# A change to a kernel

A Trainium2 kernel in raw Bass. Each change is traced through the code before it is run; then its result is given, and at the end why.

## The inputs

From the reference program:

~~~python
kernel_name = 'mk_macaron_d2_jaxref_r8_d09a91'
~~~

The reference program's inputs, by name, type and shape:

~~~text
L0_attn_x: float32 [2, 1024, 128]
L0_attn_W_Q: float32 [128, 128]
L0_attn_W_K: float32 [128, 128]
L0_attn_W_V: float32 [128, 128]
L0_attn_W_O: float32 [128, 128]
L0_ffn_Wg: float32 [128, 8]
L0_ffn_W_in: float32 [8, 128, 512]
L0_ffn_W_out: float32 [8, 256, 128]
L1_attn_ln1_g: float32 [128]
L1_attn_ln1_b: float32 [128]
L1_attn_in_W: float32 [128, 256]
L1_attn_in_b: float32 [256]
L1_attn_dw_W: float32 [128, 1, 3]
L1_attn_dw_b: float32 [128]
L1_attn_dt_W: float32 [128, 128]
L1_attn_dt_b: float32 [128]
L1_attn_b_W: float32 [128, 128]
L1_attn_b_b: float32 [128]
L1_attn_c_W: float32 [128, 128]
L1_attn_c_b: float32 [128]
L1_attn_a_log: float32 [128]
L1_attn_d_skip: float32 [128]
L1_attn_out_W: float32 [128, 128]
L1_attn_out_b: float32 [128]
L1_attn_ln2_g: float32 [128]
L1_attn_ln2_b: float32 [128]
L1_attn_f1_W: float32 [128, 256]
L1_attn_f1_b: float32 [256]
L1_attn_f2_W: float32 [256, 128]
L1_attn_f2_b: float32 [128]
L1_ffn_w_ln1: float32 [128]
L1_ffn_Wq: float32 [128, 1024]
L1_ffn_Wkva: float32 [128, 48]
L1_ffn_Wkvb: float32 [16, 512]
L1_ffn_Wo: float32 [1024, 128]
L1_ffn_w_ln2: float32 [128]
L1_ffn_Wgate: float32 [128, 8]
L1_ffn_expert_bias: float32 [8]
L1_ffn_Wg: float32 [8, 128, 64]
L1_ffn_Wu: float32 [8, 128, 64]
L1_ffn_Wd: float32 [8, 64, 128]
L1_ffn_sWg: float32 [1, 128, 64]
L1_ffn_sWu: float32 [1, 128, 64]
L1_ffn_sWd: float32 [1, 64, 128]
~~~

## The kernel

This version passes the check below. Parts that the changes do not touch are left out, as marked.

~~~python
from contextlib import ExitStack
import numpy as np
import concourse.bass as bass
from concourse import mybir
F32 = mybir.dt.float32
F16 = mybir.dt.float16
BF16 = mybir.dt.bfloat16
ALU = mybir.AluOpType
ACT = mybir.ActivationFunctionType
AX = mybir.AxisListType
P = 128
B, S, D = 2, 1024, 128
T = B * S
TT = 512
NT = T // TT
NTT = T // P
H = 16
QUAD = 4
NQ = H // QUAD
NN = B * NQ
KT = S // P
HD0 = D // H
E = 8
F0 = 256
CAP = -(-2 * T * 5 // (E * 4))
ROPE, NOPE, LAT = 32, 32, 16
I1 = 64
EPS = 1e-5
BIG = 1e30
CROW = 96
STEPS = KT * QUAD
SLOPE_PIECES = 3
UNITS = []
# ... lines 34 to 41 left out
def ring_plan(tail, ahead, build):
    plan = []
# ... lines 44 to 47 left out
                 enumerate((h, k) for h in range(2) for k in ("rope", "swap"))]
        plan += [(6 + 6 * h, "lat", h) for h in range(2)]
    if ahead:
        first, last = 5, 26
        plan += [(first + i * (last - first) // len(UNITS), "unit", u) for i, u in enumerate(UNITS)]
        plan.append((28, "turn", 0))
    return [p for _, p in sorted(enumerate(plan), key=lambda e: (e[1][0], e[0]))]
def build_program(nc, a, out):
    with ExitStack() as ctx:
        def sb(name, shape, dt=F32):
            return ctx.enter_context(nc.sbuf_tensor(name, shape, dt))
        def sem(name):
            return ctx.enter_context(nc.semaphore(name))
        XT = sb("XT", [P, T])
        XN = sb("XN", [P, T])
        YA = sb("YA", [P, T])
        QS = sb("QS", [P, H, S], F16)
        KS = sb("KS", [P, H, S], F16)
        PR = sb("PR", [P, 2, QUAD, S])
        VS = sb("VS", [P, KT, QUAD, 32])
        OS = sb("OS", [P, S])
        ON = sb("ON", [P, S])
        RD = sb("RD", [P, KT * QUAD])
        RX = sb("RX", [P, S])
        HL = sb("HL", [P, 4, T], F16)
        WM = sb("WM", [P, 6144])
        QSf = QS[:, :, :].rearrange("p h s -> p (h s)").bitcast(F32)
# ... lines 75 to 78 left out
        at = [0]
# ... lines 80 to 98 left out
        colp = sb("colp", [P, 20])
# ... lines 100 to 105 left out
        identb = sb("identb", [P, P], BF16)
        maskqk = sb("maskqk", [P, P], BF16)
        maskkq = sb("maskkq", [P, P], BF16)
        lower = sb("lower", [P, P], BF16)
        onesb = sb("onesb", [P, P], BF16)
        sel0 = sb("sel0", [P, P])
        sel1 = sb("sel1", [P, P])
        desc = sb("desc", [P, E])
        epsc = sb("epsc", [P, 4])
        BM = sb("BM", [P, 2, QUAD, KT])
        M4 = sb("M4", [P, QUAD * KT])
        CT = sb("CT", [QUAD * KT, P], F16)
        rt = PRf[:, 5120:7680].rearrange("p (n c) -> p n c", n=10)
        ohb = sb("ohb", [P, 256], BF16)
        gT = sb("gT", [P, P])
        def pr_part(o, n):
            return PRf[:, o:o + n]
        NSQ = pr_part(0, 2048).rearrange("p (a t) -> p a t", a=NT)
        NRS = pr_part(2048, 4096).rearrange("p (a b t) -> p a b t", a=NT, b=2)
        GB = pr_part(0, 8192).rearrange("p (a e t) -> p a e t", a=2, e=E)
        HLf = HL[:, :, :].rearrange("p a t -> p (a t)").bitcast(F32)
        GE = HLf[:, 0:1024].rearrange("p (a t) -> p a t", a=2)
        HID = HLf[:, 1024:2560].rearrange("p (a t) -> p a t", a=3)
        XS = HLf[:, 2560:3584].rearrange("p (a t) -> p a t", a=2)
        HGL = HLf[:, 2560:4096].rearrange("p (a t) -> p a t", a=3)
        KH, KL = OS[:, :].bitcast(F16), ON[:, :].bitcast(F16)
        V0 = YA[:, :].rearrange("p (i c) -> p i c", i=NTT)
        VL = sb("VL", [P, NTT, LAT])
        BT = sb("BT", [P, 4, TT])
        XP = QSf[:, 0:2 * (S + 2)].rearrange("p (b s) -> p b s", b=B)
        MX = QSf[:, 2560:2560 + T]
        SG = QSf[:, 5120:5120 + T]
        DTm = KSf[:, 0:T]
        BTm = KSf[:, T:2 * T]
        CTm = KSf[:, 2 * T:3 * T]
        DEC = KSf[:, 3 * T:4 * T]
        ST_ = pr_part(5120, T)
        TMP = BT[:, :, :]
        F1 = OS[:, :].rearrange("p (a t) -> p a t", a=2)
        w_inp = sb("w_inp", [P, 2, P])
        w_dbc = sb("w_dbc", [P, 3, P])
        w_outp = sb("w_outp", [P, P])
        w_f1 = sb("w_f1", [P, 2, P])
        w_f2 = sb("w_f2", [P, 2, P])
        ps = [ctx.enter_context(nc.psum_tensor(f"ps{i}", [P, 2, TT], F32)) for i in range(4)]
        def bank(i):
            return ps[i // 2][:, i % 2, :]
        RING = (4, 5)
        OUTP = ps[3]
        gate_d = [nc.dram_tensor(f"gates{k}", (E, T), F32, kind="Internal").ap() for k in range(4)]
        parts_d = nc.dram_tensor("parts", (B, 4, P, S), F16, kind="Internal").ap()
        s_x0 = sem("s_x0")
        s_w = sem("s_w")
        s_wm = sem("s_wm")
        s_wl = sem("s_wl")
        s_const = sem("s_const")
# ... lines 162 to 165 left out
        s_mean, s_xc, s_sq, s_var = sem("s_mean"), sem("s_xc"), sem("s_sq"), sem("s_var")
        s_rs, s_xn, s_lg, s_va = sem("s_rs"), sem("s_xn"), sem("s_lg"), sem("s_va")
        s_rpe, s_rdv, s_rac = sem("s_rpe"), sem("s_rdv"), sem("s_rac")
        s_gw, s_gb, s_xs = sem("s_gw"), sem("s_gb"), sem("s_xs")
        s_ag, s_ge, s_hid, s_out = sem("s_ag"), sem("s_ge"), sem("s_hid"), sem("s_out")
        s_hg = sem("s_hg")
        s_zero = sem("s_zero")
# ... lines 173 to 190 left out
        s_sp, s_sa, s_sd, s_so = sem("s_sp"), sem("s_sa"), sem("s_sd"), sem("s_so")
# ... lines 192 to 198 left out
            def up(self, ins):
                ins.then_inc(self.s, 1)
                self.n = self.n + 1
            def wait(self):
                self.eng.wait_ge(self.s, self.n)
            def link(self, ins):
                self.up(ins)
                self.wait()
# ... lines 207 to 209 left out
        def tsl(t, n=TT):
            return bass.ds(t * n, n)
        def sp_load(sp):
# ... lines 213 to 227 left out
            for dst, src in ((wqn, a["wqn"]), (wkb, a["wkb"]), (won, a["won"])):
                sp.dma_start(dst, src).then_inc(s_wc, 16)
        N_WFIRST = 16 * 13
        def load_moe_weights(sp):
            sp.dma_start(w_in, a["W_in"].rearrange("e p f -> p e f")).then_inc(s_wm, 16)
            sp.dma_start(w_out, a["W_out"].rearrange("e (c p) o -> p e c o", p=P)).then_inc(s_wm, 16)
        N_CONST = 12
        def pool_const(pool):
            ch = Chain(pool, s_pool)
            for m in (identf, sel0, sel1):
                ch.up(pool.memset(m[:, :], 0.0))
            for m in (identb, maskqk, maskkq):
                ch.up(pool.memset(m[:, :], 0.0))
            ch.up(pool.memset(lower[:, :], 1.0))
            ch.wait()
            for m in (identf, identb):
                pool.affine_select(out=m[:, :], in_=m[:, :], compare_op=ALU.not_equal, fill=1.0, base=0,
                                   pattern=[[-1, P]], channel_multiplier=1).then_inc(s_const, 1)
            pool.affine_select(out=maskqk[:, :], in_=maskqk[:, :], compare_op=ALU.is_ge, fill=-BIG, base=0,
                               pattern=[[-1, P]], channel_multiplier=1).then_inc(s_const, 1)
            pool.affine_select(out=maskkq[:, :], in_=maskkq[:, :], compare_op=ALU.is_ge, fill=-BIG, base=0,
                               pattern=[[1, P]], channel_multiplier=-1).then_inc(s_const, 1)
            pool.affine_select(out=lower[:, :], in_=lower[:, :], compare_op=ALU.is_gt, fill=0.0, base=0,
                               pattern=[[1, P]], channel_multiplier=-1).then_inc(s_const, 1)
            for m, r in ((sel0, HD0), (sel1, LAT)):
                pool.affine_select(out=m[:, :].rearrange("p (j c) -> p j c", j=QUAD),
                                   in_=m[:, :].rearrange("p (j c) -> p j c", j=QUAD),
                                   compare_op=ALU.not_equal, fill=1.0, base=-r,
                                   pattern=[[-32, QUAD], [0, 32]], channel_multiplier=1).then_inc(s_const, 1)
            pool.memset(onesb[:, :], 1.0).then_inc(s_const, 1)
            pool.memset(mean_w[:, :], 1.0 / D).then_inc(s_const, 1)
            pool.memset(ones1[:, :], 1.0).then_inc(s_const, 1)
            pool.memset(BM[:, :, :, :], -3e38).then_inc(s_const, 1)
            for e in range(E):
                ins = pool.memset(desc[:, e:e + 1], float(E - e))
            pool.memset(epsc[:, 0:1], EPS)
            ins = pool.memset(epsc[:, 1:2], EPS * EPS)
            ins.then_inc(s_const, 1)
# ... lines 266 to 277 left out
        def norm_src(mode):
            return YA if mode in ("rms", "ln2") else XT
# ... lines 280 to 314 left out
        def act_norm(act, k, mode, ch):
# ... lines 316 to 325 left out
            for t in range(NT):
                act.wait_ge(s_va, 4 * k + t + 1)
                if n == 2:
                    ch.wait()
                act.activation(NRS[:, t, 0:n, :], NRS[:, t, 0:n, :], ACT.Exp, scale=-0.5).then_inc(s_rs, 1)
        def pe_router(pe, r, kn, w, bias, cap):
            pe.wait_ge(s_xn, 4 * (kn + 1))
            for i in range(NTT):
                o = bank(0)[:, i * E:(i + 1) * E]
                ins = pe.matmul(o, XN[:, i * P:(i + 1) * P], w, start=True, stop=not bias)
                if bias:
                    ins = pe.matmul(o, ones1[0:1, :], brow[0:1, :], start=False, stop=True)
            ins.then_inc(s_rpe, 1)
            if cap:
                pe.wait_ge(s_rdv, 3 * r + 2)
                pe.matmul(bank(1)[:, 0:256], lower[:, :], ohb[:, :], start=True, stop=True)
                pe.matmul(bank(2)[:, 0:256], onesb[:, :], ohb[:, :], start=True, stop=True).then_inc(s_rpe, 1)
            pe.wait_ge(s_rdv, 3 * r + 3)
            ins = pe.transpose(bank(3)[:, 0:P], rt[:, 0, 0:P], identf[:, :])
            ins.then_inc(s_rpe, 1 if cap else 2)
        def act_router(act, r):
            act.wait_ge(s_rdv, 3 * r + 1)
            act.activation(rt[:, 1, 0:P], rt[:, 0, 0:P], ACT.Exp).then_inc(s_rac, 1)
        def dve_router(dve, r, cap, ch):
            def v3(i, o=0):
                return rt[:, i, o:o + P].rearrange("p (i e) -> p i e", e=E)
            def over_e(x):
                return x.unsqueeze(2).to_broadcast([P, NTT, E])
            m = [rt[:, 9, 16 * q:16 * q + 16] for q in range(8)]
            dve.wait_ge(s_rpe, 3 * r + 1)
            lg = bank(0)[:, 0:P].rearrange("p (i e) -> p i e", e=E)
            ch.link(dve.tensor_reduce(m[0], lg, AX.X, ALU.max))
            dve.tensor_tensor(v3(0), lg, over_e(m[0]), ALU.subtract).then_inc(s_rdv, 1)
            dve.wait_ge(s_rac, r + 1)
            ch.link(dve.tensor_reduce(m[1], v3(1), AX.X, ALU.add))
            ch.link(dve.reciprocal(m[2], m[1]))
            ch.link(dve.tensor_tensor(v3(2), v3(1), over_e(m[2]), ALU.mult))
            def best(p, w, oh):
                ch.link(dve.tensor_reduce(m[3], p, AX.X, ALU.max))
                ch.link(dve.tensor_tensor(w, p, over_e(m[3]), ALU.is_equal))
                ch.link(dve.tensor_tensor(w, w, desc[:, :].unsqueeze(1).to_broadcast([P, NTT, E]), ALU.mult))
                ch.link(dve.tensor_reduce(m[4], w, AX.X, ALU.max))
                ch.link(dve.tensor_tensor(oh, w, over_e(m[4]), ALU.is_equal))
            best(v3(2), v3(3), v3(4, 0))
            ch.link(dve.scalar_tensor_tensor(out=v3(5), in0=v3(4, 0), scalar=-2.0, in1=v3(2),
                                             op0=ALU.mult, op1=ALU.add))
            best(v3(5), v3(3), v3(4, P))
            oh = rt[:, 4, :]
            if cap:
                dve.tensor_copy(ohb[:, :], oh).then_inc(s_rdv, 1)
                dve.wait_ge(s_rpe, 3 * r + 2)
                ch.link(dve.tensor_copy(rt[:, 5, :], bank(2)[:, 0:256]))
                src = 5
                for step, dst in ((8, 6), (16, 7), (32, 6), (64, 7), (128, 6)):
                    ch.up(dve.tensor_copy(rt[:, dst, 0:step], rt[:, src, 0:step]))
                    ch.link(dve.tensor_tensor(rt[:, dst, step:256], rt[:, src, step:256],
                                              rt[:, src, 0:256 - step], ALU.add))
                    src = dst
                ch.link(dve.tensor_tensor(rt[:, 7, :], rt[:, 6, :], rt[:, 5, :], ALU.subtract))
                ch.link(dve.tensor_tensor(rt[:, 7, :], rt[:, 7, :], bank(1)[:, 0:256], ALU.add))
                ch.link(dve.scalar_tensor_tensor(out=rt[:, 8, :], in0=rt[:, 7, :], scalar=float(CAP), in1=oh,
                                                 op0=ALU.is_lt, op1=ALU.mult))
                kept = rt[:, 8, :]
            else:
                ch.up(dve.tensor_copy(rt[:, 8, 0:8], oh[:, 0:8]))
                dve.tensor_copy(ohb[:, 0:8], oh[:, 0:8]).then_inc(s_rdv, 1)
                kept = oh
            ch.wait()
            ch.link(dve.tensor_tensor(rt[:, 5, 0:P], kept[:, 0:P], kept[:, P:256], ALU.add))
            ch.link(dve.tensor_tensor(v3(5), v3(5), v3(2), ALU.mult))
            ch.link(dve.tensor_reduce(m[5], v3(5), AX.X, ALU.add))
            if cap:
                ch.link(dve.tensor_scalar(m[5], m[5], 1e-9, None, ALU.max))
            ch.link(dve.reciprocal(m[6], m[5]))
            dve.tensor_tensor(rt[:, 0, 0:P].rearrange("p (e i) -> p i e", e=E), v3(5), over_e(m[6]),
                              ALU.mult).then_inc(s_rdv, 1)
            dve.wait_ge(s_rpe, 3 * r + 3)
            dve.tensor_copy(gT[:, :], bank(3)[:, 0:P]).then_inc(s_hg, 1)
        def sp_gates(sp, r, halves):
            sp.wait_ge(s_hg, r + 1)
            sp.dma_start(gate_d[r].rearrange("e (i t) -> (e i) t", t=P), gT[:, :]).then_inc(s_gw, 16)
            sp.wait_ge(s_gw, 16 * (r + 1))
            for t in range(NT):
                if t >= 2:
                    sp.wait_ge(s_xs, 4 * r + t - 1)
                if halves:
                    for h in range(2):
                        src = gate_d[r].rearrange("(g h) t -> h g t", h=2)[h:h + 1, :, t * TT:(t + 1) * TT]
                        sp.dma_start(GB[64 * h:64 * h + 64, t % 2, 0:4, :],
                                     src.to_broadcast([64, 4, TT])).then_inc(s_gb, 16)
                else:
                    src = gate_d[r].unsqueeze(0)[:, :, t * TT:(t + 1) * TT]
                    sp.dma_start(GB[:, t % 2, :, :], src.to_broadcast([P, E, TT])).then_inc(s_gb, 32)
                sp.wait_ge(s_gb, 32 * (4 * r + t + 1))
        ST0 = 2 * E
        ST1 = 5
        def ag_base(r):
            return (0, NT * ST0, 2 * NT * ST0, 2 * NT * ST0 + NT * ST1)[r]
        def pairbank(u, g):
            return bank(2 + 2 * (u % 3) + g)
        XSB = (0, NT * E, 2 * NT * E, 2 * NT * E)
        s_xg = sem("s_xg")
        def pool_moe0(pool, r):
            for t in range(NT):
                pool.wait_ge(s_gb, 32 * (4 * r + t + 1))
                for e in range(E):
                    n = t * E + e
                    if n >= 2:
                        pool.wait_ge(s_ag, ag_base(r) + 2 * (n - 1))
                    ins = pool.tensor_tensor(XS[:, n % 2, :], XN[:, tsl(t)], GB[:, t % 2, e, :], ALU.mult)
                    ins.then_inc(s_xg, 1)
                    if r == 0 and E <= n < E + H:
                        if n == E:
                            pool.wait_ge(s_compd, 2)
                        pool.memset(QS[:, n - E, :].bitcast(F32), 0.0).then_inc(s_zero, 1)
                pool.wait_ge(s_xg, XSB[r] + (t + 1) * E)
                pool.memset(epsc[:, 3:4], 0.0).then_inc(s_xs, 1)
# ... lines 443 to 486 left out
        def rows1(g):
            return P if g < 4 else I1
# ... lines 489 to 519 left out
        def hgl_base(r):
            return (r - 2) * NT * ST1
# ... lines 522 to 538 left out
        def pool_moe1(pool, r):
            base = ag_base(r)
            for u in range(NT * ST1):
                t, g = u // ST1, u % ST1
                n = rows1(g)
                if g == 0:
                    pool.wait_ge(s_gb, 32 * (4 * r + t + 1))
                pool.wait_ge(s_hgl, hgl_base(r) + u + 1)
                if u >= 3:
                    pool.wait_ge(s_out, base + u - 2)
                if g < 4:
                    pool.tensor_tensor(HID[:, u % 3, :], HGL[:, u % 3, :], GB[:, t % 2, g, :],
                                       ALU.mult).then_inc(s_hid, 1)
                else:
                    pool.tensor_copy(HID[0:n, u % 3, :], HGL[0:n, u % 3, :]).then_inc(s_hid, 1)
                if g == 4:
                    pool.wait_ge(s_hid, base + u + 1)
                    pool.memset(epsc[:, 3:4], 0.0).then_inc(s_xs, 1)
# ... lines 557 to 561 left out
        def quad_builds(m):
            return [(kind, m, h) for h in range(2) for kind in ("rope", "swap", "lat")]
        PROLOGUE = ([("qk", w, 2 * b_ + t) for b_ in range(B) for w in range(2) for t in range(2)]
# ... lines 565 to 571 left out
        TAIL = [("den", 0)] + [("spread", h) for h in range(2)] + [("proj", h) for h in range(2)]
# ... lines 573 to 602 left out
        STK = (6 * 16, 4 * 16)
# ... lines 604 to 879 left out
        KDMA = 16 * 6
        ZERO = (2 * H + 3, 2 * H + 3 + 3, 2 * H + 3 + 6)
        def pool_attn_setup(pool, k):
            if k:
                pool.wait_ge(s_xup, setup_after[k])
                pool.memset(KS[:, B:2 * B, :].rearrange("p h s -> p (h s)").bitcast(F32), 0.0).then_inc(s_zero, 1)
                pool.wait_ge(s_zero, ZERO[k] - 2)
                pool.memset(KS[CROW:CROW + 1, 0:B, :].rearrange("p h s -> p (h s)"), -1.0).then_inc(s_zero, 1)
                pool.wait_ge(s_zero, ZERO[k] - 1)
                pool.memset(VS[:, :, :, LAT:LAT + 1].rearrange("p a j c -> p (a j) c"), 1.0).then_inc(s_zero, 1)
                pool.wait_ge(s_zero, ZERO[k])
                return
            for h in range(H):
                pool.memset(KS[:, h, :].bitcast(F32), 0.0).then_inc(s_zero, 1)
            pool.memset(VS[:, :, :, :].rearrange("p a j c -> p (a j c)"), 0.0).then_inc(s_zero, 1)
            pool.wait_ge(s_zero, H + 1)
            pool.memset(KS[CROW:CROW + 1, :, :].rearrange("p h s -> p (h s)"), -1.0).then_inc(s_zero, 1)
            pool.wait_ge(s_zero, H + 2)
            pool.memset(VS[:, :, :, HD0:HD0 + 1].rearrange("p a j c -> p (a j) c"), 1.0).then_inc(s_zero, 1)
# ... lines 899 to 1079 left out
        N_WL = 16 * 10
# ... lines 1081 to 1092 left out
            act.copy(w_lat[:, :, :].rearrange("p g m -> p (g m)"), bank(6)).then_inc(s_compd, 1)
            act.wait_ge(s_comp, 2)
            act.copy(wo1[:, :, :].rearrange("p g m -> p (g m)"), bank(7)).then_inc(s_compd, 1)
        def pe_scan(pe, kn):
            for t in range(NT):
                if t == 0:
                    pe.wait_ge(s_xn, 4 * (kn + 1))
                else:
                    pe.wait_ge(s_sa, 2 * t)
                pe.matmul(bank(0), w_inp[:, 0, :], XN[:, tsl(t)], start=True, stop=True)
                pe.matmul(bank(1), w_inp[:, 1, :], XN[:, tsl(t)], start=True, stop=True).then_inc(s_sp, 1)
            for t in range(NT):
                pe.wait_ge(s_sd, 1 + t // 2)
                if t:
                    pe.wait_ge(s_so, t)
                for w in range(3):
                    ins = pe.matmul(bank(2 + w), w_dbc[:, w, :], MX[:, tsl(t)], start=True, stop=True)
                ins.then_inc(s_sp, 1)
            for t in range(NT):
                pe.wait_ge(s_sd, 3 + t // 2)
                if t >= 2:
                    pe.wait_ge(s_ya, 4 + t - 1)
                pe.matmul(bank(5 + t % 2), w_outp[:, :], DTm[:, tsl(t)], start=True, stop=True).then_inc(s_sp, 1)
        def act_scan(act, ch):
            for t in range(NT):
                b_, o = divmod(t * TT, S)
                act.wait_ge(s_sp, t + 1)
                act.activation(XP[:, b_, 1 + o:1 + o + TT], bank(0), ACT.Identity,
                               bias=colp[:, C_INB0:C_INB0 + 1]).then_inc(s_sa, 1)
                act.activation(SG[:, tsl(t)], bank(1), ACT.Sigmoid, bias=colp[:, C_INB1:C_INB1 + 1]).then_inc(s_sa, 1)
            ch.link(act.activation(colw[:, 2:3], colp[:, C_A:C_A + 1], ACT.Exp))
            ch.link(act.mul(colw[:, 3:4], colw[:, 2:3], -1.0))
            for t in range(NT):
                act.wait_ge(s_sp, NT + t + 1)
                ch.up(act.activation(BTm[:, tsl(t)], bank(3), ACT.Tanh, bias=colp[:, C_BB:C_BB + 1]))
                ch.up(act.activation(CTm[:, tsl(t)], bank(4), ACT.Tanh, bias=colp[:, C_CB:C_CB + 1]))
                ch.link(act.activation(DEC[:, tsl(t)], bank(2), ACT.Abs, bias=colp[:, C_DTB:C_DTB + 1]))
                ch.link(act.activation(DEC[:, tsl(t)], DEC[:, tsl(t)], ACT.Exp, scale=-1.0))
                act.activation(DEC[:, tsl(t)], DEC[:, tsl(t)], ACT.Ln, bias=1.0).then_inc(s_sa, 1)
            for t in range(NT):
                act.wait_ge(s_so, t + 1)
                act.activation(DEC[:, tsl(t)], DTm[:, tsl(t)], ACT.Exp, scale=colw[:, 3:4]).then_inc(s_sa, 1)
        def dve_scan(dve, kn, ch):
            def col(c):
                return colp[:, c:c + 1]
            dve.wait_ge(s_xn, 4 * (kn + 1))
            for b_ in range(B):
                ch.up(dve.memset(XP[:, b_, 0:1], 0.0))
                ch.up(dve.memset(XP[:, b_, S + 1:S + 2], 0.0))
            for b_ in range(B):
                dve.wait_ge(s_sa, 4 * (b_ + 1))
                ch.wait()
                m = MX[:, b_ * S:(b_ + 1) * S]
                ch.link(dve.tensor_scalar(m, XP[:, b_, 1:S + 1], col(C_DW1), col(C_DWB), ALU.mult, ALU.add))
                ch.link(dve.scalar_tensor_tensor(out=m, in0=XP[:, b_, 0:S], scalar=col(C_DW0), in1=m,
                                                 op0=ALU.mult, op1=ALU.add))
                dve.scalar_tensor_tensor(out=m, in0=XP[:, b_, 2:S + 2], scalar=col(C_DW2), in1=m,
                                         op0=ALU.mult, op1=ALU.add).then_inc(s_sd, 1)
            for t in range(NT):
                dve.wait_ge(s_sa, 2 * NT + t + 1)
                ch.link(dve.tensor_scalar(DTm[:, tsl(t)], bank(2), col(C_DTB), 0.0, ALU.add, ALU.max))
                dve.tensor_tensor(DTm[:, tsl(t)], DTm[:, tsl(t)], DEC[:, tsl(t)], ALU.add).then_inc(s_so, 1)
            for b_ in range(B):
                c = slice(b_ * S, (b_ + 1) * S)
                dve.wait_ge(s_sa, 3 * NT + 2 * (b_ + 1))
                dve.wait_ge(s_so, NT)
                ch.link(dve.tensor_tensor(BTm[:, c], BTm[:, c], DTm[:, c], ALU.mult))
                ch.link(dve.tensor_tensor(BTm[:, c], BTm[:, c], MX[:, c], ALU.mult))
                ch.link(dve.tensor_tensor_scan(ST_[:, c], DEC[:, c], BTm[:, c], 0.0, ALU.mult, ALU.add))
                ch.link(dve.tensor_tensor(ST_[:, c], ST_[:, c], CTm[:, c], ALU.mult))
                ch.link(dve.scalar_tensor_tensor(out=ST_[:, c], in0=MX[:, c], scalar=col(C_DSK), in1=ST_[:, c],
                                                 op0=ALU.mult, op1=ALU.add))
                dve.tensor_tensor(DTm[:, c], ST_[:, c], SG[:, c], ALU.mult).then_inc(s_sd, 1)
            for t in range(NT):
                dve.wait_ge(s_sp, 2 * NT + t + 1)
                dve.scalar_tensor_tensor(out=YA[:, tsl(t)], in0=bank(5 + t % 2), scalar=col(C_OB),
                                         in1=YA[:, tsl(t)], op0=ALU.add, op1=ALU.add).then_inc(s_ya, 1)
        def pe_ffn(pe, kn):
            pe.wait_ge(s_xn, 4 * (kn + 1))
            for t in range(NT):
                if t:
                    pe.wait_ge(s_sa, 4 * NT + 2 * t)
                pe.matmul(bank(0), w_f1[:, 0, :], XN[:, tsl(t)], start=True, stop=True)
                pe.matmul(bank(1), w_f1[:, 1, :], XN[:, tsl(t)], start=True, stop=True).then_inc(s_sp, 1)
                pe.wait_ge(s_sa, 4 * NT + 2 * (t + 1))
                if t >= 2:
                    pe.wait_ge(s_xup, xup_base["scan", 0] + t - 1)
                pe.matmul(bank(2 + t % 2), w_f2[:, 0, :], F1[:, 0, :], start=True, stop=False)
                pe.matmul(bank(2 + t % 2), w_f2[:, 1, :], F1[:, 1, :], start=False, stop=True).then_inc(s_sp, 1)
        def act_ffn(act):
            for t in range(NT):
                act.wait_ge(s_sp, 3 * NT + 2 * t + 1)
                for c in range(2):
                    act.activation(F1[:, c, :], bank(c), ACT.Gelu,
                                   bias=colp[:, C_F1B0 + c:C_F1B0 + c + 1]).then_inc(s_sa, 1)
        def dve_ffn(dve, ch):
            for t in range(NT):
                dve.wait_ge(s_sp, 3 * NT + 2 * (t + 1))
                ch.link(dve.scalar_tensor_tensor(out=YA[:, tsl(t)], in0=bank(2 + t % 2),
                                                 scalar=colp[:, C_F2B:C_F2B + 1], in1=YA[:, tsl(t)],
                                                 op0=ALU.add, op1=ALU.add))
                dve.tensor_tensor(XT[:, tsl(t)], XT[:, tsl(t)], YA[:, tsl(t)], ALU.add).then_inc(s_xup, 1)
        def pe_store(pe):
            pe.wait_ge(s_xup, xup_base["end", 0])
            for i in range(NTT):
                ins = pe.transpose(bank(i // 4)[:, (i % 4) * P:(i % 4 + 1) * P], XT[:, i * P:(i + 1) * P], identf[:, :])
# ... lines 1199 to 1215 left out
        def _(sp):
            sp_load(sp)
            sp_gates(sp, 0, False)
            sp_attn(sp, 0)
            sp.wait_ge(s_xup, 12)
            sp_gates(sp, 1, False)
            sp_last_weights(sp)
            sp_attn(sp, 1)
            sp_gates(sp, 2, True)
            sp_attn(sp, 2)
            sp_gates(sp, 3, True)
            sp_store(sp)
        @block.gpsimd
        def _(pool):
            pool_const(pool)
            ch = Chain(pool, s_pool)
            ch.n = 7
            pool_attn_setup(pool, 0)
            pool_moe0(pool, 0)
            pool_attn(pool, 0, ch)
            pool_moe0(pool, 1)
            pool_attn_setup(pool, 1)
            pool_attn(pool, 1, ch)
            pool_moe1(pool, 2)
            pool_attn_setup(pool, 2)
            pool_attn(pool, 2, ch)
            pool_moe1(pool, 3)
        @block.scalar
        def _(act):
            ch = Chain(act, s_act)
            act.wait_ge(s_const, N_CONST)
            act_norm(act, 0, "plain", ch)
            act_router(act, 0)
            act_comp(act)
            act_moe0(act, 0)
            act_norm(act, 1, "plain", ch)
            act_attn(act, 0)
            act_norm(act, 2, "plain", ch)
            act_router(act, 1)
            act_moe0(act, 1)
            act_norm(act, 3, "fused", ch)
            act_attn(act, 1)
            act_norm(act, 4, "rms", ch)
            act_router(act, 2)
            act_moe1(act, 2)
            act_norm(act, 5, "fused", ch)
            act_scan(act, ch)
            act_norm(act, 6, "ln2", ch)
            act_ffn(act)
            act_norm(act, 7, "fused", ch)
            act_attn(act, 2)
            act_norm(act, 8, "rms", ch)
            act_router(act, 3)
            act_moe1(act, 3)
# ... lines 1270 to 1300 left out
        def _(dve):
            ch = Chain(dve, s_dve)
            dve_load(dve)
            dve.wait_ge(s_const, N_CONST)
            dve.wait_ge(s_w, N_WFIRST)
            dve_norm(dve, 0, "plain")
            dve_router(dve, 0, True, ch)
            dve_moe0(dve, 0)
            dve_norm(dve, 1, "plain")
            dve_attn(dve, 0, ch)
            dve_norm(dve, 2, "plain")
            dve_router(dve, 1, True, ch)
            dve_moe0(dve, 1)
            dve_norm(dve, 3, "fused", w=colw[:, 0:1])
            dve_attn(dve, 1, ch)
            dve_norm(dve, 4, "rms", w=colw[:, 1:2])
            dve_router(dve, 2, False, ch)
            dve_moe1(dve, 2, ch)
            dve_norm(dve, 5, "fused", w=colp[:, C_L1G:C_L1G + 1], b=colp[:, C_L1B:C_L1B + 1], ch=ch)
            dve_scan(dve, 5, ch)
            dve_norm(dve, 6, "ln2", w=colp[:, C_L2G:C_L2G + 1], b=colp[:, C_L2B:C_L2B + 1], ch=ch)
            dve_ffn(dve, ch)
            dve_norm(dve, 7, "fused", w=colw[:, 0:1])
            dve_attn(dve, 2, ch)
            dve_norm(dve, 8, "rms", w=colw[:, 1:2])
            dve_router(dve, 3, False, ch)
            dve_moe1(dve, 3, ch)
            dve_store(dve)
def shape_constants():
# ... lines 1330 to 1344 left out
    return {"slopes": slope_rows, "kpos": kpos, "cosT": np.tile(c32, (4, 1)), "sinT": np.tile(s32, (4, 1))}
# ... lines 1346 to 1381 left out
def kernel(**inputs):
# ... lines 1383 to 1386 left out
    aps = {k: nc.dram_tensor(k, v.shape, mybir.dt.from_np(v.dtype), kind="ExternalInput").ap()
           for k, v in arrays.items()}
    out = nc.dram_tensor("out", (T, D), F32, kind="ExternalOutput").ap()
# ... lines 1390 to 1393 left out
~~~

## The check

Each version is built for the chip and then run in the instruction-level simulator with its race detector on. The run must end, and the outputs must be finite and agree with the reference within bounds. A version can fail by a data race, a semaphore race, a deadlock, NaN or inf, wrong values, a read of memory that it has not written, or a refusal by the build. The simulator fills memory that was never written with NaN and refuses most reads of bytes that still belong to an earlier tile.

## Change 1, to the kernel above

~~~diff
--- before.py
+++ after.py
@@ -48,9 +48,13 @@
                  enumerate((h, k) for h in range(2) for k in ("rope", "swap"))]
         plan += [(6 + 6 * h, "lat", h) for h in range(2)]
     if ahead:
-        first, last = 5, 26
-        plan += [(first + i * (last - first) // len(UNITS), "unit", u) for i, u in enumerate(UNITS)]
-        plan.append((28, "turn", 0))
+        first, last = 4, 24
+        spans = [KT - s // QUAD + 2 for s in range(first, last + 1)]
+        for i, u in enumerate(UNITS):
+            at = sum(spans) * i / len(UNITS)
+            step = next(s for s in range(len(spans)) if sum(spans[:s + 1]) > at)
+            plan.append((first + step, "unit", u))
+        plan.append((26, "turn", 0))
     return [p for _, p in sorted(enumerate(plan), key=lambda e: (e[1][0], e[0]))]
 def build_program(nc, a, out):
     with ExitStack() as ctx:
@@ -106,7 +110,8 @@
         identb = sb("identb", [P, P], BF16)
         maskqk = sb("maskqk", [P, P], BF16)
         maskkq = sb("maskkq", [P, P], BF16)
-        lower = sb("lower", [P, P], BF16)
+        lessall = sb("lessall", [P, P], BF16)
+        goon = sb("goon", [P, 256])
         onesb = sb("onesb", [P, P], BF16)
         sel0 = sb("sel0", [P, P])
         sel1 = sb("sel1", [P, P])
@@ -141,7 +146,7 @@
         DEC = KSf[:, 3 * T:4 * T]
         ST_ = pr_part(5120, T)
         TMP = BT[:, :, :]
-        F1 = OS[:, :].rearrange("p (a t) -> p a t", a=2)
+        F1 = QSf[:, 0:2048].rearrange("p (a c t) -> p a c t", a=2, c=2)
         w_inp = sb("w_inp", [P, 2, P])
         w_dbc = sb("w_dbc", [P, 3, P])
         w_outp = sb("w_outp", [P, P])
@@ -152,7 +157,7 @@
             return ps[i // 2][:, i % 2, :]
         RING = (4, 5)
         OUTP = ps[3]
-        gate_d = [nc.dram_tensor(f"gates{k}", (E, T), F32, kind="Internal").ap() for k in range(4)]
+        gate_d = nc.dram_tensor("gates", (4, E, T), F32, kind="Internal").ap()
         parts_d = nc.dram_tensor("parts", (B, 4, P, S), F16, kind="Internal").ap()
         s_x0 = sem("s_x0")
         s_w = sem("s_w")
@@ -166,7 +171,8 @@
         s_mean, s_xc, s_sq, s_var = sem("s_mean"), sem("s_xc"), sem("s_sq"), sem("s_var")
         s_rs, s_xn, s_lg, s_va = sem("s_rs"), sem("s_xn"), sem("s_lg"), sem("s_va")
         s_rpe, s_rdv, s_rac = sem("s_rpe"), sem("s_rdv"), sem("s_rac")
-        s_gw, s_gb, s_xs = sem("s_gw"), sem("s_gb"), sem("s_xs")
+        s_gw, s_xs = sem("s_gw"), sem("s_xs")
+        s_gb = [sem(f"s_gb{g}") for g in range(4)]
         s_ag, s_ge, s_hid, s_out = sem("s_ag"), sem("s_ge"), sem("s_hid"), sem("s_out")
         s_hg = sem("s_hg")
         s_zero = sem("s_zero")
@@ -231,14 +237,15 @@
         def load_moe_weights(sp):
             sp.dma_start(w_in, a["W_in"].rearrange("e p f -> p e f")).then_inc(s_wm, 16)
             sp.dma_start(w_out, a["W_out"].rearrange("e (c p) o -> p e c o", p=P)).then_inc(s_wm, 16)
-        N_CONST = 12
+        N_CONST = 13
         def pool_const(pool):
             ch = Chain(pool, s_pool)
             for m in (identf, sel0, sel1):
                 ch.up(pool.memset(m[:, :], 0.0))
             for m in (identb, maskqk, maskkq):
                 ch.up(pool.memset(m[:, :], 0.0))
-            ch.up(pool.memset(lower[:, :], 1.0))
+            ch.up(pool.memset(lessall[:, :], -1.0))
+            ch.up(pool.memset(goon[:, :], 1.0))
             ch.wait()
             for m in (identf, identb):
                 pool.affine_select(out=m[:, :], in_=m[:, :], compare_op=ALU.not_equal, fill=1.0, base=0,
@@ -247,8 +254,9 @@
                                pattern=[[-1, P]], channel_multiplier=1).then_inc(s_const, 1)
             pool.affine_select(out=maskkq[:, :], in_=maskkq[:, :], compare_op=ALU.is_ge, fill=-BIG, base=0,
                                pattern=[[1, P]], channel_multiplier=-1).then_inc(s_const, 1)
-            pool.affine_select(out=lower[:, :], in_=lower[:, :], compare_op=ALU.is_gt, fill=0.0, base=0,
-                               pattern=[[1, P]], channel_multiplier=-1).then_inc(s_const, 1)
+            pool.affine_select(out=lessall[:, :], in_=lessall[:, :], compare_op=ALU.is_ge, fill=0.0, base=0,
+                               pattern=[[-1, P]], channel_multiplier=1).then_inc(s_const, 1)
+            pool.memset(goon[:, :].rearrange("p (e b) -> p e b", e=E)[:, :, 0:1], 0.0).then_inc(s_const, 1)
             for m, r in ((sel0, HD0), (sel1, LAT)):
                 pool.affine_select(out=m[:, :].rearrange("p (j c) -> p j c", j=QUAD),
                                    in_=m[:, :].rearrange("p (j c) -> p j c", j=QUAD),
@@ -329,8 +337,9 @@
                     ch.wait()
                 act.activation(NRS[:, t, 0:n, :], NRS[:, t, 0:n, :], ACT.Exp, scale=-0.5).then_inc(s_rs, 1)
         def pe_router(pe, r, kn, w, bias, cap):
-            pe.wait_ge(s_xn, 4 * (kn + 1))
             for i in range(NTT):
+                if i % 4 == 0:
+                    pe.wait_ge(s_xn, 4 * kn + i // 4 + 1)
                 o = bank(0)[:, i * E:(i + 1) * E]
                 ins = pe.matmul(o, XN[:, i * P:(i + 1) * P], w, start=True, stop=not bias)
                 if bias:
@@ -338,7 +347,7 @@
             ins.then_inc(s_rpe, 1)
             if cap:
                 pe.wait_ge(s_rdv, 3 * r + 2)
-                pe.matmul(bank(1)[:, 0:256], lower[:, :], ohb[:, :], start=True, stop=True)
+                pe.matmul(bank(1)[:, 0:256], lessall[:, :], ohb[:, :], start=True, stop=True)
                 pe.matmul(bank(2)[:, 0:256], onesb[:, :], ohb[:, :], start=True, stop=True).then_inc(s_rpe, 1)
             pe.wait_ge(s_rdv, 3 * r + 3)
             ins = pe.transpose(bank(3)[:, 0:P], rt[:, 0, 0:P], identf[:, :])
@@ -352,50 +361,48 @@
             def over_e(x):
                 return x.unsqueeze(2).to_broadcast([P, NTT, E])
             m = [rt[:, 9, 16 * q:16 * q + 16] for q in range(8)]
+            first = desc[:, :].unsqueeze(1).to_broadcast([P, NTT, E])
             dve.wait_ge(s_rpe, 3 * r + 1)
             lg = bank(0)[:, 0:P].rearrange("p (i e) -> p i e", e=E)
             ch.link(dve.tensor_reduce(m[0], lg, AX.X, ALU.max))
             dve.tensor_tensor(v3(0), lg, over_e(m[0]), ALU.subtract).then_inc(s_rdv, 1)
-            dve.wait_ge(s_rac, r + 1)
-            ch.link(dve.tensor_reduce(m[1], v3(1), AX.X, ALU.add))
-            ch.link(dve.reciprocal(m[2], m[1]))
-            ch.link(dve.tensor_tensor(v3(2), v3(1), over_e(m[2]), ALU.mult))
-            def best(p, w, oh):
-                ch.link(dve.tensor_reduce(m[3], p, AX.X, ALU.max))
-                ch.link(dve.tensor_tensor(w, p, over_e(m[3]), ALU.is_equal))
-                ch.link(dve.tensor_tensor(w, w, desc[:, :].unsqueeze(1).to_broadcast([P, NTT, E]), ALU.mult))
-                ch.link(dve.tensor_reduce(m[4], w, AX.X, ALU.max))
-                ch.link(dve.tensor_tensor(oh, w, over_e(m[4]), ALU.is_equal))
-            best(v3(2), v3(3), v3(4, 0))
-            ch.link(dve.scalar_tensor_tensor(out=v3(5), in0=v3(4, 0), scalar=-2.0, in1=v3(2),
+            dve.wait_ge(s_rdv, 3 * r + 1)
+            ch.link(dve.scalar_tensor_tensor(out=v3(3), in0=v3(0), scalar=0.0, in1=first,
+                                             op0=ALU.is_equal, op1=ALU.mult))
+            ch.link(dve.tensor_reduce(m[4], v3(3), AX.X, ALU.max))
+            ch.link(dve.tensor_tensor(v3(4, 0), v3(3), over_e(m[4]), ALU.is_equal))
+            ch.link(dve.scalar_tensor_tensor(out=v3(5), in0=v3(4, 0), scalar=-BIG, in1=v3(0),
                                              op0=ALU.mult, op1=ALU.add))
-            best(v3(5), v3(3), v3(4, P))
+            ch.link(dve.tensor_reduce(m[3], v3(5), AX.X, ALU.max))
+            ch.link(dve.tensor_tensor(v3(3), v3(5), over_e(m[3]), ALU.is_equal))
+            ch.link(dve.tensor_tensor(v3(3), v3(3), first, ALU.mult))
+            ch.link(dve.tensor_reduce(m[4], v3(3), AX.X, ALU.max))
+            ch.link(dve.tensor_tensor(v3(4, P), v3(3), over_e(m[4]), ALU.is_equal))
             oh = rt[:, 4, :]
             if cap:
-                dve.tensor_copy(ohb[:, :], oh).then_inc(s_rdv, 1)
+                def by_e(x):
+                    return x.rearrange("p (b e) -> p e b", e=E)
+                def eb(x):
+                    return x.rearrange("p (e b) -> p e b", e=E)
+                dve.tensor_copy(eb(ohb[:, :]), by_e(oh)).then_inc(s_rdv, 1)
+                dve.wait_ge(s_rac, r + 1)
+                ch.up(dve.tensor_reduce(m[1], v3(1), AX.X, ALU.add))
                 dve.wait_ge(s_rpe, 3 * r + 2)
-                ch.link(dve.tensor_copy(rt[:, 5, :], bank(2)[:, 0:256]))
-                src = 5
-                for step, dst in ((8, 6), (16, 7), (32, 6), (64, 7), (128, 6)):
-                    ch.up(dve.tensor_copy(rt[:, dst, 0:step], rt[:, src, 0:step]))
-                    ch.link(dve.tensor_tensor(rt[:, dst, step:256], rt[:, src, step:256],
-                                              rt[:, src, 0:256 - step], ALU.add))
-                    src = dst
-                ch.link(dve.tensor_tensor(rt[:, 7, :], rt[:, 6, :], rt[:, 5, :], ALU.subtract))
-                ch.link(dve.tensor_tensor(rt[:, 7, :], rt[:, 7, :], bank(1)[:, 0:256], ALU.add))
-                ch.link(dve.scalar_tensor_tensor(out=rt[:, 8, :], in0=rt[:, 7, :], scalar=float(CAP), in1=oh,
-                                                 op0=ALU.is_lt, op1=ALU.mult))
+                ch.link(dve.tensor_tensor_scan(rt[:, 6, :], goon[:, :], bank(2)[:, 0:256], 0.0, ALU.mult, ALU.add))
+                ch.link(dve.tensor_tensor(rt[:, 7, :], rt[:, 6, :], bank(1)[:, 0:256], ALU.add))
+                ch.link(dve.scalar_tensor_tensor(out=by_e(rt[:, 8, :]), in0=eb(rt[:, 7, :]), scalar=float(CAP),
+                                                 in1=by_e(oh), op0=ALU.is_lt, op1=ALU.mult))
                 kept = rt[:, 8, :]
             else:
-                ch.up(dve.tensor_copy(rt[:, 8, 0:8], oh[:, 0:8]))
-                dve.tensor_copy(ohb[:, 0:8], oh[:, 0:8]).then_inc(s_rdv, 1)
+                dve.memset(ohb[:, 0:8], 0.0).then_inc(s_rdv, 1)
+                dve.wait_ge(s_rac, r + 1)
                 kept = oh
-            ch.wait()
             ch.link(dve.tensor_tensor(rt[:, 5, 0:P], kept[:, 0:P], kept[:, P:256], ALU.add))
-            ch.link(dve.tensor_tensor(v3(5), v3(5), v3(2), ALU.mult))
+            ch.link(dve.tensor_tensor(v3(5), v3(5), v3(1), ALU.mult))
             ch.link(dve.tensor_reduce(m[5], v3(5), AX.X, ALU.add))
             if cap:
-                ch.link(dve.tensor_scalar(m[5], m[5], 1e-9, None, ALU.max))
+                ch.link(dve.scalar_tensor_tensor(out=m[5], in0=m[1], scalar=1e-9, in1=m[5],
+                                                 op0=ALU.mult, op1=ALU.max))
             ch.link(dve.reciprocal(m[6], m[5]))
             dve.tensor_tensor(rt[:, 0, 0:P].rearrange("p (e i) -> p i e", e=E), v3(5), over_e(m[6]),
                               ALU.mult).then_inc(s_rdv, 1)
@@ -408,15 +415,18 @@
             for t in range(NT):
                 if t >= 2:
                     sp.wait_ge(s_xs, 4 * r + t - 1)
-                if halves:
-                    for h in range(2):
-                        src = gate_d[r].rearrange("(g h) t -> h g t", h=2)[h:h + 1, :, t * TT:(t + 1) * TT]
-                        sp.dma_start(GB[64 * h:64 * h + 64, t % 2, 0:4, :],
-                                     src.to_broadcast([64, 4, TT])).then_inc(s_gb, 16)
-                else:
-                    src = gate_d[r].unsqueeze(0)[:, :, t * TT:(t + 1) * TT]
-                    sp.dma_start(GB[:, t % 2, :, :], src.to_broadcast([P, E, TT])).then_inc(s_gb, 32)
-                sp.wait_ge(s_gb, 32 * (4 * r + t + 1))
+                for g in range(4):
+                    if halves:
+                        for h in range(2):
+                            src = gate_d[r, 2 * g + h:2 * g + h + 1, t * TT:(t + 1) * TT]
+                            sp.dma_start(GB[64 * h:64 * h + 64, t % 2, g, :],
+                                         src.to_broadcast([64, TT])).then_inc(s_gb[g], 16)
+                    else:
+                        src = gate_d[r, 2 * g:2 * g + 2, t * TT:(t + 1) * TT].unsqueeze(0)
+                        sp.dma_start(GB[:, t % 2, 2 * g:2 * g + 2, :],
+                                     src.to_broadcast([P, 2, TT])).then_inc(s_gb[g], 32)
+                for g in range(4):
+                    sp.wait_ge(s_gb[g], 32 * (4 * r + t + 1))
         ST0 = 2 * E
         ST1 = 5
         def ag_base(r):
@@ -427,8 +437,9 @@
         s_xg = sem("s_xg")
         def pool_moe0(pool, r):
             for t in range(NT):
-                pool.wait_ge(s_gb, 32 * (4 * r + t + 1))
                 for e in range(E):
+                    if e % 2 == 0:
+                        pool.wait_ge(s_gb[e // 2], 32 * (4 * r + t + 1))
                     n = t * E + e
                     if n >= 2:
                         pool.wait_ge(s_ag, ag_base(r) + 2 * (n - 1))
@@ -541,8 +552,8 @@
             for u in range(NT * ST1):
                 t, g = u // ST1, u % ST1
                 n = rows1(g)
-                if g == 0:
-                    pool.wait_ge(s_gb, 32 * (4 * r + t + 1))
+                if g < 4:
+                    pool.wait_ge(s_gb[g], 32 * (4 * r + t + 1))
                 pool.wait_ge(s_hgl, hgl_base(r) + u + 1)
                 if u >= 3:
                     pool.wait_ge(s_out, base + u - 2)
@@ -1093,20 +1104,27 @@
             act.copy(w_lat[:, :, :].rearrange("p g m -> p (g m)"), bank(6)).then_inc(s_compd, 1)
             act.wait_ge(s_comp, 2)
             act.copy(wo1[:, :, :].rearrange("p g m -> p (g m)"), bank(7)).then_inc(s_compd, 1)
+        A_ABS, A_LN, A_DEC, A_FFN = 2 * NT, 3 * NT, 4 * NT, 5 * NT
+        s_sg = sem("s_sg")
+        def dbc_bank(t, w):
+            return bank(2 + 3 * (t % 2) + w)
         def pe_scan(pe, kn):
             for t in range(NT):
+                pe.wait_ge(s_xn, 4 * kn + t + 1)
+                if t >= 2:
+                    pe.wait_ge(s_sa, 2 * (t - 1))
                 if t == 0:
                     pe.wait_ge(s_xn, 4 * (kn + 1))
-                else:
-                    pe.wait_ge(s_sa, 2 * t)
-                pe.matmul(bank(0), w_inp[:, 0, :], XN[:, tsl(t)], start=True, stop=True)
-                pe.matmul(bank(1), w_inp[:, 1, :], XN[:, tsl(t)], start=True, stop=True).then_inc(s_sp, 1)
+                pe.matmul(bank(2 * (t % 2)), w_inp[:, 0, :], XN[:, tsl(t)], start=True, stop=True)
+                pe.matmul(bank(2 * (t % 2) + 1), w_inp[:, 1, :], XN[:, tsl(t)], start=True,
+                          stop=True).then_inc(s_sp, 1)
+            pe.wait_ge(s_sa, A_ABS)
             for t in range(NT):
                 pe.wait_ge(s_sd, 1 + t // 2)
-                if t:
-                    pe.wait_ge(s_so, t)
+                if t >= 2:
+                    pe.wait_ge(s_sa, A_ABS + t - 1)
                 for w in range(3):
-                    ins = pe.matmul(bank(2 + w), w_dbc[:, w, :], MX[:, tsl(t)], start=True, stop=True)
+                    ins = pe.matmul(dbc_bank(t, w), w_dbc[:, w, :], MX[:, tsl(t)], start=True, stop=True)
                 ins.then_inc(s_sp, 1)
             for t in range(NT):
                 pe.wait_ge(s_sd, 3 + t // 2)
@@ -1117,21 +1135,35 @@
             for t in range(NT):
                 b_, o = divmod(t * TT, S)
                 act.wait_ge(s_sp, t + 1)
-                act.activation(XP[:, b_, 1 + o:1 + o + TT], bank(0), ACT.Identity,
+                act.activation(XP[:, b_, 1 + o:1 + o + TT], bank(2 * (t % 2)), ACT.Identity,
                                bias=colp[:, C_INB0:C_INB0 + 1]).then_inc(s_sa, 1)
-                act.activation(SG[:, tsl(t)], bank(1), ACT.Sigmoid, bias=colp[:, C_INB1:C_INB1 + 1]).then_inc(s_sa, 1)
+                act.activation(SG[:, tsl(t)], bank(2 * (t % 2) + 1), ACT.Sigmoid,
+                               bias=colp[:, C_INB1:C_INB1 + 1]).then_inc(s_sa, 1)
             ch.link(act.activation(colw[:, 2:3], colp[:, C_A:C_A + 1], ACT.Exp))
             ch.link(act.mul(colw[:, 3:4], colw[:, 2:3], -1.0))
             for t in range(NT):
                 act.wait_ge(s_sp, NT + t + 1)
-                ch.up(act.activation(BTm[:, tsl(t)], bank(3), ACT.Tanh, bias=colp[:, C_BB:C_BB + 1]))
-                ch.up(act.activation(CTm[:, tsl(t)], bank(4), ACT.Tanh, bias=colp[:, C_CB:C_CB + 1]))
-                ch.link(act.activation(DEC[:, tsl(t)], bank(2), ACT.Abs, bias=colp[:, C_DTB:C_DTB + 1]))
-                ch.link(act.activation(DEC[:, tsl(t)], DEC[:, tsl(t)], ACT.Exp, scale=-1.0))
+                act.activation(BTm[:, tsl(t)], dbc_bank(t, 1), ACT.Tanh, bias=colp[:, C_BB:C_BB + 1])
+                act.activation(CTm[:, tsl(t)], dbc_bank(t, 2), ACT.Tanh, bias=colp[:, C_CB:C_CB + 1])
+                act.wait_ge(s_so, t + 1)
+                act.activation(DEC[:, tsl(t)], dbc_bank(t, 0), ACT.Abs,
+                               bias=colp[:, C_DTB:C_DTB + 1]).then_inc(s_sa, 1)
+                act.wait_ge(s_sa, A_ABS + t + 1)
+                ch.up(act.activation(DEC[:, tsl(t)], DEC[:, tsl(t)], ACT.Exp, scale=-1.0))
+            ch.wait()
+            for t in range(NT):
                 act.activation(DEC[:, tsl(t)], DEC[:, tsl(t)], ACT.Ln, bias=1.0).then_inc(s_sa, 1)
             for t in range(NT):
-                act.wait_ge(s_so, t + 1)
+                act.wait_ge(s_so, NT + t + 1)
                 act.activation(DEC[:, tsl(t)], DTm[:, tsl(t)], ACT.Exp, scale=colw[:, 3:4]).then_inc(s_sa, 1)
+        def pool_scan(pool):
+            for t in range(NT):
+                if t % 2 == 0:
+                    pool.wait_ge(s_sd, 1 + t // 2)
+                pool.wait_ge(s_sa, A_ABS + t + 1)
+                pool.tensor_tensor(BTm[:, tsl(t)], BTm[:, tsl(t)], MX[:, tsl(t)], ALU.mult)
+                pool.tensor_tensor(CTm[:, tsl(t)], CTm[:, tsl(t)], SG[:, tsl(t)], ALU.mult).then_inc(s_sg, 1)
+                pool.tensor_tensor(SG[:, tsl(t)], MX[:, tsl(t)], SG[:, tsl(t)], ALU.mult).then_inc(s_sg, 1)
         def dve_scan(dve, kn, ch):
             def col(c):
                 return colp[:, c:c + 1]
@@ -1149,45 +1181,58 @@
                 dve.scalar_tensor_tensor(out=m, in0=XP[:, b_, 2:S + 2], scalar=col(C_DW2), in1=m,
                                          op0=ALU.mult, op1=ALU.add).then_inc(s_sd, 1)
             for t in range(NT):
-                dve.wait_ge(s_sa, 2 * NT + t + 1)
-                ch.link(dve.tensor_scalar(DTm[:, tsl(t)], bank(2), col(C_DTB), 0.0, ALU.add, ALU.max))
+                dve.wait_ge(s_sp, NT + t + 1)
+                dve.tensor_scalar(DTm[:, tsl(t)], dbc_bank(t, 0), col(C_DTB), 0.0, ALU.add,
+                                  ALU.max).then_inc(s_so, 1)
+            dve.wait_ge(s_so, NT)
+            for t in range(NT):
+                dve.wait_ge(s_sa, A_LN + t + 1)
                 dve.tensor_tensor(DTm[:, tsl(t)], DTm[:, tsl(t)], DEC[:, tsl(t)], ALU.add).then_inc(s_so, 1)
+            dve.wait_ge(s_so, 2 * NT)
             for b_ in range(B):
                 c = slice(b_ * S, (b_ + 1) * S)
-                dve.wait_ge(s_sa, 3 * NT + 2 * (b_ + 1))
-                dve.wait_ge(s_so, NT)
+                dve.wait_ge(s_sg, 4 * (b_ + 1))
                 ch.link(dve.tensor_tensor(BTm[:, c], BTm[:, c], DTm[:, c], ALU.mult))
-                ch.link(dve.tensor_tensor(BTm[:, c], BTm[:, c], MX[:, c], ALU.mult))
+                dve.wait_ge(s_sa, A_DEC + 2 * (b_ + 1))
                 ch.link(dve.tensor_tensor_scan(ST_[:, c], DEC[:, c], BTm[:, c], 0.0, ALU.mult, ALU.add))
                 ch.link(dve.tensor_tensor(ST_[:, c], ST_[:, c], CTm[:, c], ALU.mult))
-                ch.link(dve.scalar_tensor_tensor(out=ST_[:, c], in0=MX[:, c], scalar=col(C_DSK), in1=ST_[:, c],
-                                                 op0=ALU.mult, op1=ALU.add))
-                dve.tensor_tensor(DTm[:, c], ST_[:, c], SG[:, c], ALU.mult).then_inc(s_sd, 1)
+                dve.scalar_tensor_tensor(out=DTm[:, c], in0=SG[:, c], scalar=col(C_DSK), in1=ST_[:, c],
+                                         op0=ALU.mult, op1=ALU.add).then_inc(s_sd, 1)
             for t in range(NT):
                 dve.wait_ge(s_sp, 2 * NT + t + 1)
                 dve.scalar_tensor_tensor(out=YA[:, tsl(t)], in0=bank(5 + t % 2), scalar=col(C_OB),
                                          in1=YA[:, tsl(t)], op0=ALU.add, op1=ALU.add).then_inc(s_ya, 1)
         def pe_ffn(pe, kn):
-            pe.wait_ge(s_xn, 4 * (kn + 1))
-            for t in range(NT):
-                if t:
-                    pe.wait_ge(s_sa, 4 * NT + 2 * t)
-                pe.matmul(bank(0), w_f1[:, 0, :], XN[:, tsl(t)], start=True, stop=True)
-                pe.matmul(bank(1), w_f1[:, 1, :], XN[:, tsl(t)], start=True, stop=True).then_inc(s_sp, 1)
-                pe.wait_ge(s_sa, 4 * NT + 2 * (t + 1))
+            def down(t):
+                pe.wait_ge(s_sa, A_FFN + 2 * (t + 1))
                 if t >= 2:
                     pe.wait_ge(s_xup, xup_base["scan", 0] + t - 1)
-                pe.matmul(bank(2 + t % 2), w_f2[:, 0, :], F1[:, 0, :], start=True, stop=False)
-                pe.matmul(bank(2 + t % 2), w_f2[:, 1, :], F1[:, 1, :], start=False, stop=True).then_inc(s_sp, 1)
+                for c in range(2):
+                    ins = pe.matmul(bank(2 + t % 2), w_f2[:, c, :], F1[:, t % 2, c, :], start=(c == 0), stop=(c == 1))
+                ins.then_inc(s_sp, 1)
+            pe.wait_ge(s_xn, 4 * (kn + 1))
+            for t in range(NT):
+                if t >= 2:
+                    pe.wait_ge(s_sa, A_FFN + 2 * (t - 1))
+                for c in range(2):
+                    ins = pe.matmul(bank(4 * (t % 2) + c), w_f1[:, c, :], XN[:, tsl(t)], start=True, stop=True)
+                ins.then_inc(s_sp, 1)
+                if t:
+                    down(t - 1)
+            down(NT - 1)
+        def out_count(t):
+            return 3 * NT + (2 * t + 3 if t < NT - 1 else 2 * NT)
         def act_ffn(act):
             for t in range(NT):
-                act.wait_ge(s_sp, 3 * NT + 2 * t + 1)
+                act.wait_ge(s_sp, 3 * NT + 1 if t == 0 else 3 * NT + 2 * t)
+                if t >= 2:
+                    act.wait_ge(s_sp, out_count(t - 2))
                 for c in range(2):
-                    act.activation(F1[:, c, :], bank(c), ACT.Gelu,
+                    act.activation(F1[:, t % 2, c, :], bank(4 * (t % 2) + c), ACT.Gelu,
                                    bias=colp[:, C_F1B0 + c:C_F1B0 + c + 1]).then_inc(s_sa, 1)
         def dve_ffn(dve, ch):
             for t in range(NT):
-                dve.wait_ge(s_sp, 3 * NT + 2 * (t + 1))
+                dve.wait_ge(s_sp, out_count(t))
                 ch.link(dve.scalar_tensor_tensor(out=YA[:, tsl(t)], in0=bank(2 + t % 2),
                                                  scalar=colp[:, C_F2B:C_F2B + 1], in1=YA[:, tsl(t)],
                                                  op0=ALU.add, op1=ALU.add))
@@ -1229,7 +1274,7 @@
         def _(pool):
             pool_const(pool)
             ch = Chain(pool, s_pool)
-            ch.n = 7
+            ch.n = 8
             pool_attn_setup(pool, 0)
             pool_moe0(pool, 0)
             pool_attn(pool, 0, ch)
@@ -1237,6 +1282,7 @@
             pool_attn_setup(pool, 1)
             pool_attn(pool, 1, ch)
             pool_moe1(pool, 2)
+            pool_scan(pool)
             pool_attn_setup(pool, 2)
             pool_attn(pool, 2, ch)
             pool_moe1(pool, 3)
~~~

### Trace

1. The hunks in order.
- `ring_plan`: units get steps 4..24, weighted by `spans`; "turn" moves from 28 to 26.
- `lower` becomes `lessall`; `goon` [P,256] F32 is new (1 KiB per partition).
- `F1` moves from OS to `QSf[:, 0:2048]`, with two slots.
- `gate_d` becomes one DRAM tensor (4,E,T); `s_gb` becomes four semaphores.
- `pool_const`: N_CONST 13, chain start 8.
- `pe_router` waits per tile; `dve_router` has new top-2, scan and normalisation.
- `sp_gates`, `pool_moe0` and `pool_moe1`: a semaphore per gate group.
- Scan: new banks, new `s_sa`/`s_so` counts, new `pool_scan`, new `s_sg`.
- FFN: PE runs one tile ahead; F1 and banks have two slots; new `out_count`.

2. Constants. Chain increments before `ch.wait()` are 3+3+1+1 = 8, and `ch.n = 8` agrees. `s_const` gets 2 (ident), 2 (masks), 1 (lessall), 1 (goon zeros), 2 (sel), then onesb, mean_w, ones1, BM, epsc: 13. This matches N_CONST. The second write of `goon` comes after the wait. SBUF grows by 1 KiB, so no space sum is needed.

3. Is the capacity position still right? `lessall[k,m]` is -1 where k-m >= 0, else 0, so bank 1 holds minus the count over k >= m. `ohb` is written as (e b), and `goon` is 0 at b=0 of each expert, 1 elsewhere. `tensor_tensor_scan` over bank 2 gives the inclusive sum over blocks within an expert. The sum of the two is earlier blocks plus k < m, the old exclusive position. The values are small integers. `by_e`/`eb` both give [P,8,32], and the result lands in (b e) order in rt[8]. Each DVE operation here has at most one PSUM tensor. Closed.

4. Top-2. rt[0] is logit minus maximum, so the best is exactly 0.0. `desc` breaks ties by lowest index, as before. The second pass adds -1e30 to the best; this is finite. Gates: exp over the kept sum, with floor 1e-9*m[1]; the softmax divisor cancels. m[1] is written under `ch.up`, and later links cover it. The removed `ch.wait()` guarded rt[8] and `ohb[0:8]`; rt[8] is now under a link, and the non-cap path does not use it.

5. Does the earlier write of rt[3] hit NRS? NRS tile 3 is PRf 5120:6144, the same bytes as rt[0..3]. DVE first passes `wait_ge(s_rpe, 3*r+1)`, whose matmul follows `s_xn` at 4(kn+1), so all normalised tiles are finished. ACT reads rt[0] for Exp; DVE rewrites rt[0] only after `s_rac`. Closed.

6. `pe_router` at i=0 waits only for `s_xn` 4kn+1, then writes bank 0 while tiles 1..3 of the norm may still be read from PSUM. XN tile i//4 itself is covered: i=0, 4, 8, 12 wait for +1, +2, +3, +4. Which banks the norm uses for tiles 1..3 is in the left-out `pe_norm` and `act_norm`. If bank 0 is reused there, this would be a conflict; nothing printed shows it.

7. Gates. In halves mode each g gets two DMAs of 16; otherwise one of 32. At r=0,t=0 each semaphore reaches 32; at r=3,t=3 it reaches 512 = 32*16. SP waits for all four before the next t, so increments of two trips do not mix. Pool waits before e=0,2,4,6, or before each g<4, covering its slice. Slot reuse at t>=2 still waits on `s_xs`. `gate_d[r, 2g+h]` is the same row as the old (g h) split. The read follows `s_gw` 16(r+1). Closed.

8. Scan, first phase. PE writes banks 0,1 / 2,3 / 0,1 / 2,3; t=2 waits `s_sa` 2, t=3 waits 4. The full `s_xn` wait at t=0 stays. `s_sa` ends at 8 = A_ABS.

9. Scan, dbc phase. Even t uses banks 2,3,4 and odd t 5,6,7. PE first waits `s_sa` 8, so banks 2,3 are drained. At t=2 it waits 9: Abs(0), behind the two Tanh on ACT's strict FIFO and behind `s_so` 1, so DVE has read bank 2 too. DVE and ACT both read `dbc_bank(t,0)`, but ACT waits `s_so` t+1 first, so there is no same-bank collision. Their other simultaneous reads are on different banks.

10. Counts: Abs takes `s_sa` 9..12, Ln 13..16, Exp 17..20, so A_LN=12, A_DEC=16, A_FFN=20 agree. `s_so` is 4 after relu and 8 after the add. Cycle check: Abs(3) needs relu(3), which needs `s_sp` 8, which needs Abs(1). Ln follows all Exp through `ch.wait()`. No cycle.

11. `pool_scan`: t=0 waits `s_sd` 1 and `s_sa` 9, t=2 waits 2 and 11. BTm and CTm tiles are written before Abs(t); SG was written in phase one. The third operation overwrites SG after the second reads it. Could cores disagree? The Trainium skill (GPSIMD Engine Reference) warns only where another core's partitions are involved; here every operand is lane-local and each core takes its share in order, though no wait stands between the SG read and the overwrite. `s_sg` is 4 after t=1 and 8 after t=3, matching `4*(b_+1)`. No operand is PSUM.

12. DVE tail: BTm*DTm follows `s_so` 8; the scan waits `s_sa` 18, then 20, so ACT has finished reading DTm[c] before it is overwritten. Algebra: ST*(C*SG) + DSK*(MX*SG) equals the old (ST*C+DSK*MX)*SG. PE's output banks 5,6 follow `s_sd` 3, hence all dbc reads.

13. FFN. PE increments: up0=13, up1=14, down0=15, up2=16, down1=17, up3=18, down2=19, down3=20. `out_count` gives 15,17,19,20; ACT waits 13,14,16,18. All agree. F1 slot reuse at t=2 waits 15; banks 0,1 at t=2 wait `s_sa` 22. down(2) waits for DVE's first `s_xup`, which needs only 15. No cycle.

14. Does F1 in QS hit live data? It covers QSf 0:2048, inside XP, whose last reader is DVE's MX computation before the scan; MX starts at 2560. `pool_attn_setup(2)` touches only KS and VS. The QS builders of attention 2 are left out, but XP already dirtied the same bytes. PE's last F1 read is before the final `s_xup`.

15. `ring_plan`: spans sum to 144 and `at` < 144, so `next` always finds a step; units stay in 4..24, "turn" is at 26. Whether units at step 4 or the turn at 26 overtake a tail use rests on left-out ring code; no printed line contradicts it.

16. No fault appears in the printed lines. The riskiest new access that can be followed is the in-place BTm/CTm/SG work on Pool, closed against ACT and DVE by `s_sa` A_ABS+t+1 and `s_sg`. Residual doubt lies in the early bank 0 write (step 6) and the moved ring units (step 15), where a fault would most likely be a data race. The forecast is a pass.

Verdict before the run: it passes the check (chance of passing: 76 in 100).

### Result

The version passed the check.

## Why change 1 passed

A near version failed with a data race:

~~~text
PsumBankConflict: PSUM bank conflict (core 0): Activation READ(ps1) and the earlier DVE READ(ps1) both use PSUM bank 2, partitions 0-31, and nothing orders them: the earlier instruction is DVE instruction #1174 and engine Activation is only synchronized with DVE instructions through #1170.
[cut]
~~~

From that version to this one:

~~~diff
--- before.py
+++ after.py
@@ -1124,5 +1124,4 @@
                 if t >= 2:
                     pe.wait_ge(s_sa, A_ABS + t - 1)
-                    pe.wait_ge(s_so, t - 1)
                 for w in range(3):
                     ins = pe.matmul(dbc_bank(t, w), w_dbc[:, w, :], MX[:, tsl(t)], start=True, stop=True)
@@ -1147,4 +1146,5 @@
                 act.activation(BTm[:, tsl(t)], dbc_bank(t, 1), ACT.Tanh, bias=colp[:, C_BB:C_BB + 1])
                 act.activation(CTm[:, tsl(t)], dbc_bank(t, 2), ACT.Tanh, bias=colp[:, C_CB:C_CB + 1])
+                act.wait_ge(s_so, t + 1)
                 act.activation(DEC[:, tsl(t)], dbc_bank(t, 0), ACT.Abs,
                                bias=colp[:, C_DTB:C_DTB + 1]).then_inc(s_sa, 1)
~~~

The easiest break is in the new scan phase. DVE's `tensor_scalar(DTm[:, tsl(t)], dbc_bank(t, 0), ...)` and Activation's `ACT.Abs` read the same bank, 2 for even t and 5 for odd t, and both can start on the same PE increment, `s_sp` at NT+t+1. Two reads collide as well: the Trainium skill (PSUM page) lists a ScalarE read with a VectorE read on one bank and quadrant among the pairs that raise the error, and the message applies the same rule.

The line that holds is `act.wait_ge(s_so, t + 1)`, since each DVE read increments `s_so` as it completes. The near version lacked it. Its message names Activation and DVE reads of ps1, bank 2, with nothing ordering them. That is likely the Abs and the `tensor_scalar` of an even t; the message does not say which t. That version made PE wait `s_so` at t-1 instead, which orders bank reuse but not the two readers.

Dropping that PE wait is safe. PE at t waits `A_ABS + t - 1`, the completion of Abs(t-2), and Abs(t-2) had itself waited for `s_so` t-1. The two Tanh reads come before that Abs on a strict FIFO engine. The simulator pass does not settle how the chip behaves.

The trace in hindsight. Step 9 decided it: it saw both engines read `dbc_bank(t, 0)` and closed the pair with `s_so` t+1, the line the near version lacked. Step 4 has one false statement: "The removed `ch.wait()` guarded rt[8] and `ohb[0:8]`". Only the rt[8] copy was under `ch.up`; the `ohb[0:8]` copy was issued after it and incremented `s_rdv` instead, so the chain wait, which counts only up to the rt[8] copy, did not cover it. The conclusion stands. The other counts recompute: 13 constants, `s_sa` 8, 12, 16, 20, `out_count` 15, 17, 19, 20, and spans 144. Step 6 (early bank 0 write against left-out norm code) and step 15 (left-out ring code) stayed open; the pass settles both for the simulator's check only. Step 14 was open in the same way on the QS builders of attention 2, which are not printed. Step 2's "so no space sum is needed" does not follow: a small growth can still pass the limit, and only the build that passed shows that 1 KiB more fits.

To carry over. When a change lets ScalarE and VectorE both read one PSUM bank after the same matmul, look for a semaphore wait that orders the two readers with each other; a wait on PE before it reuses the bank does not do this.
